# A change to a kernel

A Trainium2 kernel in Tile for eight cores. Each change is traced through the code before it is run; then its result is given, and at the end why.

## The inputs

From the reference program:

~~~python
kernel_name = 'mk_prb_d1_jaxref_r8_ec6bf3'
_drawn_inputs = setup_float32
def setup_float32(seed: int=0):
    np.random.seed(seed)
    _w = jnp.asarray
    def _L0_attn_setup():
        import jax, jax.numpy as jnp
        import numpy as np
        import math
        EMB = 128
        HEADS = 16
        B, S = (2, 256)
        key = jax.random.key(0)
        k_x, k_wq, k_bq, k_wu, k_bu = jax.random.split(key, 5)
        lim = 1.0 / math.sqrt(EMB)
        x = jax.random.normal(k_x, (B, S, EMB), dtype=jnp.float32)
        wq = jax.random.uniform(k_wq, (EMB, EMB), jnp.float32, -lim, lim)
        bq = jax.random.uniform(k_bq, (EMB,), jnp.float32, -lim, lim)
        wu = jax.random.uniform(k_wu, (EMB, EMB), jnp.float32, -lim, lim)
        bu = jax.random.uniform(k_bu, (EMB,), jnp.float32, -lim, lim)
        return {'x': x, 'wq': wq, 'bq': bq, 'wu': wu, 'bu': bu}
    _L0_attn_in = _L0_attn_setup()
    def _L0_ffn_setup():
        import jax, jax.numpy as jnp
        import numpy as np
        D_IN, D_HID = (128, 512)
        def _ternary(key, shape):
            return jax.random.randint(key, shape, -1, 2).astype(jnp.float32)
        def _tlin(x, w, s):
            return jnp.einsum('bsi,oi->bso', x, w) * s
        key = jax.random.key(0)
        ks = jax.random.split(key, 12)
        inv = lambda fan: 1.0 / np.sqrt(fan).astype(np.float32)
        return {'x': jax.random.normal(ks[0], (4, 256, D_IN), dtype=jnp.float32), 'w1_w': _ternary(ks[1], (D_HID, D_IN)), 'w1_s': jax.random.uniform(ks[2], (D_HID,), dtype=jnp.float32) * inv(D_IN), 'w2_w': _ternary(ks[3], (D_HID, D_IN)), 'w2_s': jax.random.uniform(ks[4], (D_HID,), dtype=jnp.float32) * inv(D_IN), 'h1_w': _ternary(ks[5], (D_HID, D_HID)), 'h1_s': jax.random.uniform(ks[6], (D_HID,), dtype=jnp.float32) * inv(D_HID), 'h2_w': _ternary(ks[7], (D_HID, D_HID)), 'h2_s': jax.random.uniform(ks[8], (D_HID,), dtype=jnp.float32) * inv(D_HID), 'w3_w': _ternary(ks[9], (D_IN, D_HID)), 'w3_s': jax.random.uniform(ks[10], (D_IN,), dtype=jnp.float32) * inv(D_HID)}
    _L0_ffn_in = _L0_ffn_setup()
    _d = {'L0_attn_x': _L0_attn_in['x'], 'L0_attn_wq': _L0_attn_in['wq'], 'L0_attn_bq': _L0_attn_in['bq'], 'L0_attn_wu': _L0_attn_in['wu'], 'L0_attn_bu': _L0_attn_in['bu'], 'L0_ffn_w1_w': _L0_ffn_in['w1_w'], 'L0_ffn_w1_s': _L0_ffn_in['w1_s'], 'L0_ffn_w2_w': _L0_ffn_in['w2_w'], 'L0_ffn_w2_s': _L0_ffn_in['w2_s'], 'L0_ffn_h1_w': _L0_ffn_in['h1_w'], 'L0_ffn_h1_s': _L0_ffn_in['h1_s'], 'L0_ffn_h2_w': _L0_ffn_in['h2_w'], 'L0_ffn_h2_s': _L0_ffn_in['h2_s'], 'L0_ffn_w3_w': _L0_ffn_in['w3_w'], 'L0_ffn_w3_s': _L0_ffn_in['w3_s']}
    _x0 = _d['L0_attn_x']
    _d['L0_attn_x'] = jax.random.normal(jax.random.fold_in(jax.random.key(0), 1), (32, 256, 128), dtype=_x0.dtype)
    del _x0
    return _d
def setup_float32(seed=0):
    import zlib
    import numpy as np
    out = dict(_drawn_inputs(seed))
    spreads = {}
    factors = {}
    for name, (base, spread) in spreads.items():
        noise = np.random.default_rng([zlib.crc32(name.encode()), seed]).standard_normal(out[name].shape)
        drawn = base * np.exp(spread * noise) if base else spread * noise
        out[name] = jnp.asarray(drawn.astype(out[name].dtype))
    for name, factor in factors.items():
        out[name] = (out[name] * factor).astype(out[name].dtype)
    return out
def setup_inputs():
    return {k: jnp.asarray(v).astype(jnp.bfloat16) for k, v in setup_float32(0).items()}
~~~

## The kernel

This version passes the check below.

~~~python
from contextlib import ExitStack
from concourse import mybir
from concourse.masks import make_identity
from concourse.replica_groups import get_cc_xor_peer_info
F32 = mybir.dt.float32
BF = mybir.dt.bfloat16
AF = mybir.ActivationFunctionType
OP = mybir.AluOpType
AX = mybir.AxisListType
ET = mybir.EngineType
def input_shard_spec():
    return {"L0_attn_x": (("core_a", "core_b", "hbm"), None, None)}
def kernel(tc, ins, outs):
    with ExitStack() as st:
        _body(tc, ins, outs, st)
def _body(tc, ins, outs, st):
    nc = tc.nc
    out = outs[0]
    x_d = ins["L0_attn_x"]
    sb = st.enter_context(tc.sbuf_pool(name="sb", bufs=1))
    pp = st.enter_context(tc.sbuf_pool(name="pp", bufs=3))
    early = st.enter_context(ExitStack())
    psS = early.enter_context(tc.psum_pool(name="psS", bufs=3))
    psM = early.enter_context(tc.psum_pool(name="psM", bufs=2))
    st.enter_context(tc.manual_schedule(engines={ET.PE, ET.Activation, ET.DVE, ET.SP, ET.Pool}))
    def sbt(name, shape, dt=BF):
        return sb.tile(shape, dt, name=name)
    def big():
        return psS.tile([128, 2, 512], F32, name="S")
    def bank():
        return psM.tile([128, 512], F32, name="M")
    cur = [None, 2]
    evac = []
    def flush():
        for f in evac:
            f()
        evac.clear()
        cur[1] = 2
    def slot():
        if cur[1] == 2:
            flush()
            cur[:] = bank(), 1
            return cur[0][:, 0:256]
        cur[1] = 2
        return cur[0][:, 256:512]
    def full():
        flush()
        return bank()
    xs = sbt("xs", [128, 4, 2, 128])
    xv = x_d.rearrange("b (p a) e -> p b a e", a=2)
    nc.sync.dma_start(out=xs[:, 0:2], in_=xv[:, 0:2])
    nc.scalar.dma_start(out=xs[:, 2:4], in_=xv[:, 2:4])
    zz = sbt("zz", [128, 512])
    nc.vector.memset(zz[:], 0.0)
    bq4 = sbt("bq4", [128, 16])
    nc.vector.memset(bq4[:], 0.0)
    eps = sbt("eps", [128, 1], F32)
    nc.vector.memset(eps[:], 1e-5)
    scr = sbt("scr", [128, 2], F32)
    nc.scalar.activation(out=scr[:, 0:1], in_=eps[:], func=AF.Sqrt)
    wqz = sbt("wqz", [128, 16, 32])
    nc.vector.memset(wqz[:], 0.0)
    wqn = sbt("wqn", [128, 128])
    nc.scalar.dma_start(out=wqn[:], in_=ins["L0_attn_wq"][:, :])
    def tload(name, kc, n):
        t = sbt(name + "_t", [128, kc, n])
        for ci in range(kc):
            nc.sync.dma_start_transpose(out=t[:, ci, :], in_=ins[name][:, 128 * ci:128 * ci + 128])
        return t
    def bload(name, n):
        t = sbt(name + "_b", [128, n])
        nc.sync.dma_start(out=t[:], in_=ins[name].rearrange("(o e) -> o e", o=1).to_broadcast([128, n]))
        return t
    w1b = bload("L0_ffn_w1_s", 512)
    w1r = tload("L0_ffn_w1_w", 1, 512)
    w2b = bload("L0_ffn_w2_s", 512)
    w2r = tload("L0_ffn_w2_w", 1, 512)
    h1b = bload("L0_ffn_h1_s", 512)
    h1r = tload("L0_ffn_h1_w", 4, 512)
    bub = bload("L0_attn_bu", 128)
    wun = sbt("wun", [128, 128])
    nc.sync.dma_start(out=wun[:], in_=ins["L0_attn_wu"][:, :])
    h2b = bload("L0_ffn_h2_s", 512)
    h2r = tload("L0_ffn_h2_w", 4, 512)
    s3b = bload("L0_ffn_w3_s", 128)
    w3r = tload("L0_ffn_w3_w", 4, 128)
    ident = sbt("ident", [128, 128])
    make_identity(nc, ident[:])
    I32 = sbt("I32", [128, 4, 8])
    nc.gpsimd.tensor_copy(I32[:], ident[:].rearrange("p (x q) -> p x q", x=4)[:, :, 0:8])
    bqT = ins["L0_attn_bq"].rearrange("(j d) -> d j", d=8)
    for r in range(4):
        nc.gpsimd.dma_start(out=bq4[32 * r:32 * r + 8, :], in_=bqT)
    w1T = sbt("w1T", [128, 1, 512])
    w2T = sbt("w2T", [128, 1, 512])
    h1T = sbt("h1T", [128, 4, 512])
    h2T = sbt("h2T", [128, 4, 512])
    w3T = sbt("w3T", [128, 4, 128])
    def wscale(o, i, b, ci):
        nc.gpsimd.tensor_tensor(out=o[:, ci], in0=i[:, ci], in1=b[:], op=OP.mult)
    wt = big()
    def warm(n):
        for _ in range(n):
            nc.tensor.matmul(wt[:, 0, :], lhsT=zz[:, 0:128], rhs=zz[:], start=True, stop=True, skip_group_check=True)
    st6 = sbt("st6", [128, 8, 6], F32)
    mv = sbt("mv", [128, 8, 2], F32)
    sd = sbt("sd", [128, 8], F32)
    rstd = sbt("rstd", [128, 8], F32)
    xn = sbt("xn", [128, 8, 128])
    xT = sbt("xT", [128, 1024])
    def stats(i):
        nc.vector.bn_stats(out=st6[:, i, :], in_=xs[:, i // 2, i % 2, :])
    def aggr(hf):
        for i in range(4 * hf, 4 * hf + 4):
            nc.vector.bn_aggr(out=mv[:, i, :], in_=st6[:, i, :])
    def rs(hf):
        s4 = slice(4 * hf, 4 * hf + 4)
        nc.vector.reciprocal(out=rstd[:, s4], in_=sd[:, s4])
    def sq(hf):
        s4 = slice(4 * hf, 4 * hf + 4)
        nc.scalar.activation(out=sd[:, s4], in_=mv[:, s4, 1], func=AF.Sqrt, bias=eps[:, 0:1])
    def nrm_v(i):
        nc.vector.tensor_scalar(out=xn[:, i, :], in0=xs[:, i // 2, i % 2, :], scalar1=mv[:, i, 0:1],
                                scalar2=rstd[:, i:i + 1], op0=OP.subtract, op1=OP.mult)
    def nrm_p(i):
        nc.gpsimd.tensor_scalar(out=xn[:, i, :], in0=xs[:, i // 2, i % 2, :], scalar1=mv[:, i, 0:1],
                                scalar2=rstd[:, i:i + 1], op0=OP.subtract, op1=OP.mult)
    def tr_mm(tv, srcs):
        for q, sr in enumerate(srcs):
            nc.tensor.transpose(tv[:, q * 128:q * 128 + 128], sr, ident[:])
    def bf(ap):
        return ap.bitcast(BF)
    wqt = bf(wt[:, 1, :])[:, 0:128]
    xc = bf(bank()[:])
    Vsb = sbt("Vsb", [128, 16, 2, 4, 9])
    wur = sbt("wur", [128, 2, 4, 2, 2, 8])
    resid = sbt("resid", [128, 8, 128], F32)
    res2 = sbt("res2", [128, 8, 128], F32)
    ones = sbt("ones", [128, 1])
    On = sbt("On", [128, 16, 4, 2, 2, 8])
    nc.gpsimd.memset(Vsb[:, :, :, :, 8:9], 1.0)
    nc.gpsimd.memset(ones[:], 1.0)
    warm(7)
    tr_mm(wqt, [wqn[:]])
    for i in range(4):
        stats(i)
    aggr(0)
    sq(0)
    nc.scalar.copy(wqz[:, :, 0:8], wqt.rearrange("p (j d) -> p j d", d=8))
    for i in range(4, 8):
        stats(i)
    rs(0)
    aggr(1)
    sq(1)
    nc.scalar.activation(out=scr[:, 1:2], in_=eps[:], func=AF.Exp)
    wscale(w1T, w1r, w1b, 0)
    for i in range(4):
        nrm_v(i)
    rs(1)
    nrm_p(7)
    nrm_v(4)
    warm(3)
    tr_mm(xc[:, 0:512], [xn[:, i, :] for i in range(4)])
    nc.vector.tensor_copy(xT[:, 0:512], xc[:, 0:512])
    nrm_v(5)
    nrm_v(6)
    wscale(w2T, w2r, w2b, 0)
    for ci in range(4):
        wscale(h1T, h1r, h1b, ci)
    nc.gpsimd.memset(On[:, :, :, 1], 0.0)
    def pool_late():
        wv = wun[:].rearrange("e (h b j d) -> e h j b d", h=2, b=4, j=2)
        for h in range(2):
            for jj in range(2):
                nc.gpsimd.tensor_copy(wur[:, jj, :, :, h], wv[:, h, jj].rearrange("e b (o d) -> e b o d", o=1).to_broadcast([128, 4, 2, 8]))
        nc.gpsimd.tensor_tensor(out=resid[:], in0=xs[:].rearrange("p b a e -> p (b a) e"),
                                in1=bub[:].rearrange("p (o e) -> p o e", o=1).to_broadcast([128, 8, 128]), op=OP.add)
    KX = sbt("KX", [128, 16, 16, 16])
    sil = sbt("sil", [128, 4, 1024])
    hT = sbt("hT", [128, 4, 1024])
    def q_mm(pv, y0, j0, n):
        for jj in range(n):
            for r in range(4):
                nc.tensor.matmul(pv[32 * r:32 * r + 32, jj].rearrange("k y (a q) -> k y a q", a=2), lhsT=wqz[:, j0 + jj, :],
                                 rhs=xT[:, 64 * y0:64 * y0 + 256].rearrange("k (a y r q) -> k r y a q", a=2, y=4, r=4)[:, r],
                                 start=True, stop=True, skip_group_check=True)
    def q_ev(pv, y0, ya, ny, j0, n):
        nc.vector.tensor_tensor(out=KX[:, y0 + ya:y0 + ya + ny, j0:j0 + n].rearrange("k y j q -> k j y q"), in0=pv[:, :, ya:ya + ny],
                                in1=bq4[:, j0:j0 + n].rearrange("k (j o q) -> k j o q", o=1, q=1).to_broadcast([128, n, ny, 16]), op=OP.add)
    def q_pair(k, jh):
        pv = full()[:].rearrange("k (j y q) -> k j y q", j=8, y=4)
        q_mm(pv, 4 * k, 8 * jh, 8)
        evac.append(lambda: q_ev(pv, 4 * k, 0, 4, 8 * jh, 8))
    def a_mm(u, ps):
        nc.tensor.matmul(ps, lhsT=w1T[:, 0, 128 * (u % 4):128 * (u % 4) + 128], rhs=xT[:, 512 * (u // 4):512 * (u // 4) + 512],
                         start=True, stop=True, skip_group_check=True)
    ths = {}
    def a_act(u, n, ps):
        t = ths[u] = sbt("th%d" % u, [128, n, 512], F32)
        nc.scalar.activation(out=t[:], in_=ps, func=AF.Tanh, scale=0.5)
    def a_ev(u, n, ps):
        for lo, m in ((u, min(n, 4 - u % 4)), (u + 4 - u % 4, n - (4 - u % 4))):
            if m > 0:
                nc.vector.scalar_tensor_tensor(out=sil[:, lo % 4:lo % 4 + m, 512 * (lo // 4):512 * (lo // 4) + 512], in0=ths[u][:, lo - u:lo - u + m],
                                               scalar=1.0, in1=ps[:, lo - u:lo - u + m], op0=OP.add, op1=OP.mult)
    def b_pair(k, h):
        cs = slice(256 * k, 256 * k + 256)
        ps = full()
        for i in range(2):
            c = 2 * h + i
            nc.tensor.matmul(ps[:, 256 * i:256 * i + 256], lhsT=w2T[:, 0, 128 * c:128 * c + 128], rhs=xT[:, cs],
                             start=True, stop=True, skip_group_check=True)
        evac.append(lambda: nc.vector.tensor_tensor(out=hT[:, 2 * h:2 * h + 2, cs], in0=ps[:].rearrange("p (c q) -> p c q", c=2),
                                                    in1=sil[:, 2 * h:2 * h + 2, cs], op=OP.mult))
    def v_piece(y4):
        ps = slot()
        for y in range(4):
            for h in range(2):
                o = (2 * y + h) * 32
                nc.tensor.matmul(ps[:, o:o + 32], lhsT=KX[:, y4 + y, 8 * h:8 * h + 8].rearrange("k j q -> k (j q)"),
                                 rhs=I32[:].rearrange("p x i -> p (x i)"), start=True, stop=True, skip_group_check=True)
        def ev():
            nc.vector.tensor_copy(Vsb[:, y4:y4 + 4, :, :, 0:8].rearrange("p y h x i -> p (y h x) i"),
                                  ps.rearrange("p (k i) -> p k i", i=8))
        evac.append(ev)
    SC = 1.0 / (128.0 ** 0.5)
    OT = sbt("OT", [128, 4, 16, 4, 8])
    rec = sbt("rec", [128, 16, 8], F32)
    okm = sbt("okm", [128, 16, 8])
    pre = sbt("pre", [128, 4, 1024])
    g1 = sbt("g1", [128, 4, 1024])
    g2 = sbt("g2", [128, 4, 1024])
    Ps = {}
    nxt = [None]
    def idle(n, w=512):
        if nxt[0] is None:
            nxt[0] = big()
        for _ in range(n):
            nc.tensor.matmul(nxt[0][:, 0, 0:w], lhsT=zz[:, 0:128], rhs=zz[:, 0:w], start=True, stop=True, skip_group_check=True)
    def fill(y, mid=None):
        Ss = [nxt[0] if nxt[0] is not None else big(), big()]
        nxt[0] = None
        for rp in range(2):
            for h in range(2):
                for r in (2 * rp, 2 * rp + 1):
                    nc.tensor.matmul(Ss[rp][:, r % 2, 256 * h:256 * h + 256],
                                     lhsT=KX[32 * r:32 * r + 32, y, 8 * h:8 * h + 8].rearrange("k j q -> k (j q)"),
                                     rhs=KX[32 * r:32 * r + 32, y].rearrange("k j q -> k (j q)"), start=True, stop=True, skip_group_check=True)
            if rp == 0 and mid:
                mid()
        P = pp.tile([128, 4, 2, 256], BF, name="P")
        Ps[y] = (P, Ss)
    def expo(y, rp):
        P, Ss = Ps[y]
        nc.scalar.activation(out=P[:, 2 * rp:2 * rp + 2].rearrange("p r h q -> p (r h q)"), in_=Ss[rp][:].rearrange("p r q -> p (r q)"),
                             func=AF.Exp, scale=SC)
    Oe = sbt("Oe", [128, 16, 72], F32)
    def av_mm(po, P, y):
        pov = po.rearrange("p (k i) -> p k i", i=9)
        for r in range(4):
            for hq in range(2):
                for h in range(2):
                    nc.tensor.matmul(pov[:, 2 * r + hq, :], lhsT=P[:, r, h, 128 * hq:128 * hq + 128],
                                     rhs=Vsb[:, y, h, r, :], start=h == 0, stop=h == 1, skip_group_check=True)
    def av(y):
        P, _ = Ps[y]
        ps = slot()
        av_mm(ps[:, 0:72], P, y)
        evac.append(lambda: nc.vector.tensor_copy(Oe[:, y, :], ps[:, 0:72]))
    def norm_a(y0, n, eng):
        pk = Oe[:, y0:y0 + n].rearrange("p y (s h i) -> p (y s) h i", s=4, h=2)
        rk = rec[:, y0:y0 + n].rearrange("p y (s h) -> p (y s) h", s=4)
        nc.vector.reciprocal(out=rk, in_=pk[:, :, :, 8])
        nc.vector.tensor_scalar(out=okm[:, y0:y0 + n].rearrange("p y (s h) -> p (y s) h", s=4), in0=pk[:, :, :, 8],
                                scalar1=1e30, scalar2=None, op0=OP.is_le)
        eng.tensor_tensor(out=On[:, y0:y0 + n, :, 0].rearrange("p y s h d -> p (y s) h d"), in0=pk[:, :, :, 0:8],
                          in1=rk.rearrange("p s (h o) -> p s h o", o=1).to_broadcast([128, 4 * n, 2, 8]), op=OP.mult)
    def norm_b(y0, n):
        nc.vector.transpose(out=OT[:, :, y0:y0 + n].rearrange("p k y r q -> p (y r) k q"),
                            in_=On[:, y0:y0 + n].rearrange("p y r z h d -> p (y r) (z h d)"))
    def h1_mm(ps, k, co):
        cs = slice(256 * k, 256 * k + 256)
        for ci in range(4):
            nc.tensor.matmul(ps, lhsT=h1T[:, ci, 128 * co:128 * co + 128], rhs=hT[:, ci, cs], start=ci == 0, stop=ci == 3, skip_group_check=True)
    def h1_piece(k, co):
        ps = slot()
        h1_mm(ps, k, co)
        evac.append(lambda: nc.vector.tensor_copy(pre[:, co, 256 * k:256 * k + 256], ps))
    def h1_pair(k, h):
        ps = full()
        for i in range(2):
            h1_mm(ps[:, 256 * i:256 * i + 256], k, 2 * h + i)
        evac.append(lambda: nc.vector.tensor_copy(pre[:, 2 * h:2 * h + 2, 256 * k:256 * k + 256], ps[:].rearrange("p (c q) -> p c q", c=2)))
    wuT = sbt("wuT", [128, 2, 128])
    def wu_tr():
        ps = slot()
        for k in range(2):
            nc.tensor.matmul(ps[:, k * 128:k * 128 + 128], lhsT=wur[:, k].rearrange("e b z h d -> e (b z h d)"), rhs=ident[:],
                             start=True, stop=True, skip_group_check=True)
        evac.append(lambda: nc.vector.tensor_copy(wuT[:], ps.rearrange("p (k e) -> p k e", k=2)))
    def wu_mm(k, ps):
        for a in range(2):
            for jj in range(2):
                nc.tensor.matmul(ps[:, 128 * a:128 * a + 128], lhsT=OT[:, 2 * jj + a, 4 * k:4 * k + 4].rearrange("p y r q -> p (y r q)"),
                                 rhs=wuT[:, jj, :], start=jj == 0, stop=jj == 1, skip_group_check=True)
        return lambda: nc.vector.tensor_tensor(out=res2[:, 2 * k:2 * k + 2], in0=ps.rearrange("p (a e) -> p a e", a=2),
                                               in1=resid[:, 2 * k:2 * k + 2], op=OP.add)
    def wu_piece(k):
        evac.append(wu_mm(k, slot()))
    a0 = bank()[:].rearrange("p (o q) -> p o q", o=1)
    a_mm(0, a0[:, 0])
    a_act(0, 1, a0)
    tq = big()
    q0 = tq[:].rearrange("k t (j y q) -> k (t j) y q", j=8, y=4)
    q_mm(q0, 0, 0, 16)
    q_ev(q0, 0, 0, 2, 0, 16)
    tr_mm(xc[:, 512:1024], [xn[:, i, :] for i in range(4, 8)])
    a12 = big()
    for u in (1, 2):
        a_mm(u, a12[:, u - 1, :])
    a_act(1, 2, a12[:])
    q_ev(q0, 0, 2, 2, 0, 16)
    nc.vector.tensor_copy(xT[:, 512:1024], xc[:, 512:1024])
    a_ev(1, 2, a12[:])
    a_ev(0, 1, a0)
    fill(0)
    L = lambda f, *a: (lambda: f(*a))
    H = [L(h1_piece, n // 4, n % 4) for n in range(16)]
    HH = [L(h1_pair, n // 2, n % 2) for n in range(8)]
    BB = [L(b_pair, n // 2, n % 2) for n in range(8)]
    QQ = [L(q_pair, n // 2, n % 2) for n in range(8)]
    V = [L(v_piece, 4 * k) for k in range(4)]
    W = [L(wu_piece, k) for k in range(4)]
    jobs = [[BB[0]],
            [QQ[2], BB[2]],
            [QQ[3], BB[1]],
            [H[0], BB[3]],
            [V[1], H[1]],
            [H[2], QQ[4]],
            [H[3], QQ[5]],
            [H[4], BB[4]],
            [V[2], H[5], BB[5]],
            [H[6], QQ[6]],
            [H[7], QQ[7]],
            [H[8], BB[6]],
            [V[3], H[9], BB[7]],
            [H[10], wu_tr],
            [H[11], W[0], W[1]],
            [H[12], W[2]]]
    X = {0: (3, 2), 3: (5, 2), 5: (7, 1)}
    JD = [2, 1, 1, 1, 0, 0, 0, 0, 0, 0, 0, 0, 0, 0, 1, 1]
    tanh = None
    for y in range(16):
        expo(y, 0)
        if tanh:
            tanh()
            tanh = None
        expo(y, 1)
        if y - 1 in X:
            a_ev(*X[y - 1], xps)
        pa = None
        if y in X:
            u, n = X[y]
            pa = big()[:, 0:n]
        if y == 0:
            dm = full()
            for _ in range(3):
                nc.tensor.matmul(dm[:], lhsT=zz[:, 0:128], rhs=zz[:], start=True, stop=True, skip_group_check=True)
            cur[:] = dm, 1
            V[0]()
            flush()
        if y + 1 < 16:
            idle(JD[y])
            fill(y + 1, (lambda: [a_mm(u + i, pa[:, i]) for i in range(n)]) if y in X else None)
        if y in X:
            xps = pa
            tanh = lambda u=u, n=n, pa=pa: a_act(u, n, pa)
        if y:
            av(y - 1)
        for j in jobs[y]:
            j()
        flush()
        if y and y % 4 == 0:
            norm_a(y - 4, 4, nc.gpsimd)
            pool_late() if y == 4 else None
        elif 4 < y < 11:
            i = (0, 1, 2, None, 3, 4)[y - 5]
            if i is not None and i < 4:
                wscale(h2T, h2r, h2b, i)
            elif i == 4:
                for ci in range(4):
                    wscale(w3T, w3r, s3b, ci)
        if y > 4 and y % 4 == 2:
            norm_b(y - 6, 4)
    av(15)
    H[13]()
    H[14]()
    H[15]()
    flush()
    norm_a(12, 4, nc.vector)
    norm_b(12, 4)
    early.close()
    psH = st.enter_context(tc.psum_pool(name="psH", bufs=3, reuse_waits="tile"))
    psY = st.enter_context(tc.psum_pool(name="psY", bufs=5, reuse_waits="tile"))
    def ybank():
        return psY.tile([128, 512], F32, name="Y")
    def cols(t, u):
        if u < 6:
            return t[:, :, 128 * u:128 * u + 128]
        return t[:, :, 768:1024].rearrange("p c (a q) -> p c a q", a=2)[:, :, :, 64 * (u - 6):64 * (u - 6) + 64]
    def gelu1(c0, n):
        nc.scalar.activation(out=g1[:, :, c0:c0 + n], in_=pre[:, :, c0:c0 + n], func=AF.Gelu, scale=0.5)
    for c0, n in ((0, 128), (128, 128), (256, 256), (512, 256), (768, 256)):
        gelu1(c0, n)
    Hs = {}
    Ys = {}
    def h2_mm(u):
        H = Hs[u] = psH.tile([128, 512], F32, name="H")
        rhs = cols(g1, u)
        for co in range(4):
            for ci in range(4):
                o = H[:, 128 * co:128 * co + 128]
                nc.tensor.matmul(o if u < 6 else o.rearrange("p (a q) -> p a q", a=2), lhsT=h2T[:, ci, 128 * co:128 * co + 128], rhs=rhs[:, ci],
                                 start=ci == 0, stop=ci == 3, skip_group_check=True)
        iv = H[:].rearrange("p (c q) -> p c q", c=4) if u < 6 else H[:].rearrange("p (c a q) -> p c a q", c=4, a=2)
        nc.scalar.activation(out=cols(g2, u), in_=iv, func=AF.Gelu)
    def fin(k):
        Y = ybank()
        if k < 3:
            Ys[k] = Y[:, 0:256].rearrange("p (a e) -> p a e", a=2)
            lts = [cols(g2, 2 * k + a) for a in range(2)]
        else:
            q = 64 * (k - 3)
            Ys[k] = Y[q:q + 64, 0:256].rearrange("p (a e) -> p a e", a=2)
            lts = [cols(g2, k + 3)[:, :, a] for a in range(2)]
        for a in range(2):
            for ci in range(4):
                nc.tensor.matmul(Ys[k][:, a], lhsT=lts[a][:, ci], rhs=w3T[:, ci, :], start=ci == 0, stop=ci == 3, skip_group_check=True)
    sok = sbt("sok", [1, 1], F32)
    bad = sbt("bad", [1, 1], mybir.dt.int32)
    h2_mm(0)
    h2_mm(1)
    h2_mm(2)
    okp = ybank()
    nc.tensor.matmul(okp[0:1, 0:128], lhsT=ones[:], rhs=okm[:].rearrange("p y k -> p (y k)"), start=True, stop=True, skip_group_check=True)
    nc.vector.tensor_reduce(out=sok[:], in_=okp[0:1, 0:128], axis=AX.X, op=OP.min)
    nc.vector.tensor_scalar(out=bad[:], in0=sok[:], scalar1=127.5, scalar2=None, op0=OP.is_lt)
    wu_mm(3, ybank()[:, 0:256])()
    h2_mm(3)
    fin(0)
    h2_mm(4)
    h2_mm(5)
    fin(1)
    h2_mm(6)
    fin(2)
    h2_mm(7)
    fin(3)
    fin(4)
    mrow = sbt("mrow", [128, 4, 2], F32)
    PF = sbt("PF", [128, 4, 2, 256])
    PT = sbt("PT", [128, 4, 2, 256])
    def exact():
        Z = [Hs[5], Hs[6], Hs[7]]
        for y in range(16):
            for r in range(4):
                S = Z[r % 3][:].rearrange("p (h q) -> p h q", h=2)
                m = mrow[:, r]
                for h in range(2):
                    nc.tensor.matmul(S[:, h], lhsT=KX[32 * r:32 * r + 32, y, 8 * h:8 * h + 8].rearrange("k j q -> k (j q)"),
                                     rhs=KX[32 * r:32 * r + 32, y].rearrange("k j q -> k (j q)"), start=True, stop=True, skip_group_check=True)
                nc.vector.tensor_reduce(out=m, in_=S, axis=AX.X, op=OP.max)
                nc.vector.tensor_scalar(out=m, in0=m, scalar1=-SC, scalar2=None, op0=OP.mult)
                for h in range(2):
                    nc.scalar.activation(out=PF[:, r, h], in_=S[:, h], func=AF.Exp, scale=SC, bias=m[:, h:h + 1])
            for t in range(2):
                tv = bf(Z[t][:])
                for r in range(2):
                    for hk in range(2):
                        for hq in range(2):
                            o = 512 * r + 256 * hk + 128 * hq
                            nc.tensor.transpose(tv[:, o:o + 128], PF[:, 2 * t + r, hq, 128 * hk:128 * hk + 128], ident[:])
                nc.vector.tensor_copy(PT[:, 2 * t:2 * t + 2].rearrange("p r h q -> p (r h q)"), tv)
            av_mm(Z[2][:, 0:72], PT, y)
            nc.vector.tensor_copy(Oe[:, y, :], Z[2][:, 0:72])
        norm_a(0, 16, nc.vector)
        norm_b(0, 16)
        for k in range(4):
            wu_mm(k, Z[k % 2][:, 0:256])()
    evs = [sbt("ev%d" % k, [128, 8, 256]) for k in range(4)]
    for e in evs:
        nc.gpsimd.memset(e[:, 1:8], 0.0)
    parts = [(0, 0, 128), (1, 0, 128), (2, 0, 128), (3, 0, 64), (3, 64, 64)]
    evk = [evs[b][q:q + n] for b, q, n in parts]
    ov = out.rearrange("(R b) (p a) e -> p R b (a e)", R=8, a=2)
    with tc.collective(replica_groups=[list(range(8))], shared_outs=[e[:] for e in evs], sems=5) as cc:
        cc.wait_entry_barrier(synchronizes=[e[:] for e in evs])
        unsafe = nc.values_load(bad[0:1, 0:1], min_val=0, max_val=1)
        with tc.If(unsafe > 0):
            exact()
        for k, (b, q, n) in enumerate(parts):
            nc.vector.tensor_tensor(out=evk[k][:, 0, :].rearrange("p (a e) -> p a e", a=2), in0=Ys[k], in1=res2[q:q + n, 2 * b:2 * b + 2], op=OP.add)
        for arm in tc.SwitchCoreId([ET.Pool, ET.SP], n=128):
            r = arm.logical % 8
            for k, (b, q, n) in enumerate(parts):
                if r == 0:
                    peers = [get_cc_xor_peer_info(arm.logical ^ i, i) for i in range(1, 8)]
                    cc.wait_inc(cc.sems[k], sum(bin(p.peer_dma_mask).count("1") for p in peers), acquire=[evk[k]])
                    nc.sync.dma_start(out=ov[q:q + n, :, b, :], in_=evk[k])
                else:
                    p = get_cc_xor_peer_info(arm.logical, r)
                    cc.remote_dma(evk[k][:, r, :], evk[k][:, 0, :], remote_sem=cc.sems[k], pid=p.peer_pid,
                                  routing_id=p.peer_routing_id, dma_engine_mask=p.peer_dma_mask)
~~~

## The check

Each version is built for the chip and then run in the instruction-level simulator with its race detector on. The run must end, and the outputs must be finite and agree with the reference within bounds. A version can fail by a data race, a semaphore race, a deadlock, NaN or inf, wrong values, a read of memory that it has not written, or a refusal by the build. The simulator fills memory that was never written with NaN and refuses most reads of bytes that still belong to an earlier tile. Tile gives a tile its slot at its first write; tiles of one tag take their slots in the order in which the code first writes them, while other ready work may be reordered; a deadlock over slots is found when the kernel is built. The race detector takes semaphore waits and drains, with what follows from them, as order. Queue order serves between TensorE's matmuls and transposes, except in the row-tile case below; on another engine it does not order a compute instruction's write after an earlier compute instruction's read, whatever the distance. It also counts as data races, when nothing orders them, two engines on one PSUM bank and 32-partition quadrant, reads included; two matmuls from different row tiles of one tiling mode into one bank and quadrant; and two Pool instructions in which different Q7 cores both read or both write the same 16 partitions, the cores being counted from each operand's start partition. A wait on an engine's compute instruction covers its earlier compute instructions. Most reads of SBUF or PSUM bytes last written under another tensor's name are refused, padding included.

## Change 1, to the kernel above

~~~diff
--- before.py
+++ after.py
@@ -237,30 +237,26 @@
             nxt[0] = big()
         for _ in range(n):
             nc.tensor.matmul(nxt[0][:, 0, 0:w], lhsT=zz[:, 0:128], rhs=zz[:, 0:w], start=True, stop=True, skip_group_check=True)
-    def fill(y, mid=None):
-        Ss = [nxt[0] if nxt[0] is not None else big(), big()]
+    def fill(y, h):
+        S = nxt[0] if nxt[0] is not None else big()
         nxt[0] = None
-        for rp in range(2):
-            for h in range(2):
-                for r in (2 * rp, 2 * rp + 1):
-                    nc.tensor.matmul(Ss[rp][:, r % 2, 256 * h:256 * h + 256],
-                                     lhsT=KX[32 * r:32 * r + 32, y, 8 * h:8 * h + 8].rearrange("k j q -> k (j q)"),
-                                     rhs=KX[32 * r:32 * r + 32, y].rearrange("k j q -> k (j q)"), start=True, stop=True, skip_group_check=True)
-            if rp == 0 and mid:
-                mid()
-        P = pp.tile([128, 4, 2, 256], BF, name="P")
-        Ps[y] = (P, Ss)
-    def expo(y, rp):
+        for r in range(4):
+            nc.tensor.matmul(S[:, r // 2, 256 * (r % 2):256 * (r % 2) + 256],
+                             lhsT=KX[32 * r:32 * r + 32, y, 8 * h:8 * h + 8].rearrange("k j q -> k (j q)"),
+                             rhs=KX[32 * r:32 * r + 32, y].rearrange("k j q -> k (j q)"), start=True, stop=True, skip_group_check=True)
+        if h == 0:
+            Ps[y] = pp.tile([128, 2, 4, 256], BF, name="P"), []
+        Ps[y][1].append(S)
+    def expo(y, h):
         P, Ss = Ps[y]
-        nc.scalar.activation(out=P[:, 2 * rp:2 * rp + 2].rearrange("p r h q -> p (r h q)"), in_=Ss[rp][:].rearrange("p r q -> p (r q)"),
-                             func=AF.Exp, scale=SC)
+        nc.scalar.activation(out=P[:, h].rearrange("p r q -> p (r q)"), in_=Ss[h][:].rearrange("p r q -> p (r q)"), func=AF.Exp, scale=SC)
     Oe = sbt("Oe", [128, 16, 72], F32)
     def av_mm(po, P, y):
         pov = po.rearrange("p (k i) -> p k i", i=9)
         for r in range(4):
             for hq in range(2):
                 for h in range(2):
-                    nc.tensor.matmul(pov[:, 2 * r + hq, :], lhsT=P[:, r, h, 128 * hq:128 * hq + 128],
+                    nc.tensor.matmul(pov[:, 2 * r + hq, :], lhsT=P[:, h, r, 128 * hq:128 * hq + 128],
                                      rhs=Vsb[:, y, h, r, :], start=h == 0, stop=h == 1, skip_group_check=True)
     def av(y):
         P, _ = Ps[y]
@@ -323,7 +319,8 @@
     nc.vector.tensor_copy(xT[:, 512:1024], xc[:, 512:1024])
     a_ev(1, 2, a12[:])
     a_ev(0, 1, a0)
-    fill(0)
+    fill(0, 0)
+    fill(0, 1)
     L = lambda f, *a: (lambda: f(*a))
     H = [L(h1_piece, n // 4, n % 4) for n in range(16)]
     HH = [L(h1_pair, n // 2, n % 2) for n in range(8)]
@@ -358,10 +355,9 @@
         expo(y, 1)
         if y - 1 in X:
             a_ev(*X[y - 1], xps)
-        pa = None
-        if y in X:
-            u, n = X[y]
-            pa = big()[:, 0:n]
+        nx = y < 15
+        late = nx and (y in X or y - 1 in X)
+        js = list(jobs[y])
         if y == 0:
             dm = full()
             for _ in range(3):
@@ -369,17 +365,32 @@
             cur[:] = dm, 1
             V[0]()
             flush()
-        if y + 1 < 16:
+        if y in X:
+            u, n = X[y]
+            xps = big()[:, 0:n]
+            if y:
+                for i in range(n):
+                    a_mm(u + i, xps[:, i])
+        if not late and nx:
             idle(JD[y])
-            fill(y + 1, (lambda: [a_mm(u + i, pa[:, i]) for i in range(n)]) if y in X else None)
-        if y in X:
-            xps = pa
-            tanh = lambda u=u, n=n, pa=pa: a_act(u, n, pa)
+            fill(y + 1, 0)
+            fill(y + 1, 1)
         if y:
             av(y - 1)
-        for j in jobs[y]:
+            js.pop(0)()
+        if late:
+            idle(JD[y])
+            fill(y + 1, 0)
+            if y == 0:
+                for i in range(n):
+                    a_mm(u + i, xps[:, i])
+        if y in X:
+            tanh = lambda u=u, n=n, ps=xps: a_act(u, n, ps)
+        for j in js:
             j()
         flush()
+        if late:
+            fill(y + 1, 1)
         if y and y % 4 == 0:
             norm_a(y - 4, 4, nc.gpsimd)
             pool_late() if y == 4 else None
@@ -458,7 +469,7 @@
     fin(4)
     mrow = sbt("mrow", [128, 4, 2], F32)
     PF = sbt("PF", [128, 4, 2, 256])
-    PT = sbt("PT", [128, 4, 2, 256])
+    PT = sbt("PT", [128, 2, 4, 256])
     def exact():
         Z = [Hs[5], Hs[6], Hs[7]]
         for y in range(16):
@@ -479,7 +490,7 @@
                         for hq in range(2):
                             o = 512 * r + 256 * hk + 128 * hq
                             nc.tensor.transpose(tv[:, o:o + 128], PF[:, 2 * t + r, hq, 128 * hk:128 * hk + 128], ident[:])
-                nc.vector.tensor_copy(PT[:, 2 * t:2 * t + 2].rearrange("p r h q -> p (r h q)"), tv)
+                nc.vector.tensor_copy(PT[:, :, 2 * t:2 * t + 2].rearrange("p h r q -> p r h q"), tv.rearrange("p (r h q) -> p r h q", r=2, h=2))
             av_mm(Z[2][:, 0:72], PT, y)
             nc.vector.tensor_copy(Oe[:, y, :], Z[2][:, 0:72])
         norm_a(0, 16, nc.vector)
~~~

### Trace

1. The hunks in order.
- Hunk 1a: `fill(y, h)` now fills one `big()` tile (tag `S`, `[128, 2, 512]` fp32, two PSUM banks) with four matmuls r = 0..3, into `S[:, r // 2, 256 * (r % 2):...]`. `P` becomes `[128, 2, 4, 256]`.
- Hunk 1b: `expo(y, h)` writes `P[:, h]` from `Ss[h]`; `av_mm` reads `P[:, h, r, ...]`.
- Hunk 2: `fill(0)` becomes `fill(0, 0)`, `fill(0, 1)`.
- Hunks 3 and 4: `late`, `nx`, `js`; the order of `big()`, `a_mm`, `idle`, `fill`, `av` and jobs changes (tag `S`, 3 slots; tag `M`, 2 slots).
- Hunks 5 and 6: `PT` becomes `[128, 2, 4, 256]`, and the copy from `tv` is re-indexed.

2. Banks and row tiles in `fill`, before the change. Each `S[:, t, :]` is 512 fp32 = 2048 bytes, one bank. The operands are `KX[32 * r:32 * r + 32, y, ...]`, so K = 32 and the start partition is 32r. The Trainium skill, "TensorE: Matmul & The Clock Gate", states that the row tile position follows the operands' start partition and that such matmuls run concurrently. So r names the row tile. `lhsT` has 8 × 16 = 128 columns, so the output covers 128 partitions, all four quadrants. The old target was `Ss[rp][:, r % 2, 256 * h:...]`: r = 0 in tile 0 bank 0, r = 1 in tile 0 bank 1, r = 2 in tile 1 bank 0, r = 3 in tile 1 bank 1. Each bank received one row tile only, once per h.

3. The same table after the change, for `fill(0, 0)`.
- r = 0: row tile at partition 0, bank `0 // 2` = 0, columns 0:256.
- r = 1: row tile at partition 32, bank 0, columns 256:512.
- r = 2: row tile at partition 64, bank 1, columns 0:256.
- r = 3: row tile at partition 96, bank 1, columns 256:512.

Do two row tiles now write one bank and quadrant? Yes: r = 0 and r = 1 share bank 0 on partitions 0..127, and r = 2 and r = 3 share bank 1. All four are K = 32, M = 128, so one tiling mode.

4. Does anything order r = 0 before r = 1? They are neighbours on the TensorE queue in `for r in range(4)`, with no instruction between them. Their columns are disjoint and both only read `KX`, so no data dependency joins them. A wait of r = 1 on a producer is no wait on r = 0: `KX[:, 0]` comes from `q_ev(q0, 0, 0, 2, 0, 16)`, a VectorE instruction that precedes both. Tile gives two TensorE instructions in one bank queue order only, and the check does not accept queue order across row tiles. `manual_schedule` fixes issue order and adds no semaphore in the printed lines. The Trainium skill, "PSUM — Partial Sum Buffer", states that different row tiles must not access one bank at the same time, that software has to synchronise them, and that such a pair raised the collision error when measured. The pair is an unordered same-bank write, present in `fill(0, 0)` and in all 32 calls of `fill`, on any schedule.

5. Could a deadlock over the three `S` slots stop the build first? Tiles in order of first write, each sure of a slot once the tile three places before and all earlier ones are released.
- Preamble: `wt`, `tq`, `a12`, S(0,0), S(0,1). S(0,0) follows `wt` (last read by `nc.scalar.copy(wqz...)`), S(0,1) follows `tq` (read by `q_ev`). Both readers are issued earlier.
- y = 0, late: `xps = big()` is declared, but `if y:` skips its write. `idle(2)` first writes S(1,0), which waits at the latest for a12, released by `a_ev(1, 2, ...)`. `a_mm` then writes `xps`, free after `expo(0, 0)`. `fill(1, 1)` needs S(0,1), free after `expo(0, 1)`.
- y = 1, late: live are S(1,0), x0, S(1,1). `expo(1, 0)`, tanh, `expo(1, 1)` and `a_ev` are all issued at the top. S(2,0) waits at the latest for S(1,0); S(2,1) at the latest for x0, released by `a_ev`.
- y = 2, not late: S(3,0) waits at the latest for S(1,1), S(3,1) for S(2,0); both read already.
- y = 3, late, `JD[3]` = 1: x3 needs S(2,1), S(4,0) needs S(3,0), S(4,1) needs S(3,1).
- y = 4: S(5,0) waits at the latest for x3, released by `a_ev(5, 2, xps)` at the top of y = 4; S(5,1) at the latest for S(4,0).
- y = 5: x5 waits at the latest for S(4,1), S(6,0) for S(5,0), S(6,1) for S(5,1). y = 6 repeats y = 4.
- y = 15: `nx` is false, no new tile.

Every release is issued before the write that needs it, so no cycle forms. With `JD[y]` = 0, `idle` still sets `nxt[0]`, and `fill` writes it.

6. Pool `pp`, 3 slots. P(y) is first written by `expo(y, 0)` and last read by `av(y)` in trip y + 1. P(3) needs P(0), read in trip 1. The size stays 2 × 4 × 256 × 2 = 4096 bytes.

7. Tag `M` and the jobs. For y ≥ 1 `av(y - 1)` and `js.pop(0)()` run, then the rest of `js`, then `flush()`. `fill` and `idle` call neither `slot()` nor `full()`, so the `M` sequence keeps its order. At y = 0 `js` holds `BB[0]` and runs in `for j in js`. Every list has at least one entry.

8. Reads of `KX`. `fill(y + 1, ...)` reads `KX[:, y + 1]`, all 16 j. Rows 4..7 come from `QQ[2]` (y = 1) and `QQ[3]` (y = 2), flushed before `fill(4, 0)` in y = 3. Rows 8..11 come from `QQ[4]` (y = 5) and `QQ[5]` (y = 6), before `fill(8, 0)` in y = 7. Rows 12..15 come from y = 9 and 10, before y = 11. The `fill` calls moved only later within a trip, so these reads find written bytes.

9. `xps` and `tanh`. `a_ev(*X[y - 1], xps)` stands above the reassignment, and trips 1, 4, 6 are not in `X`, so it sees the right tile. The lambda binds `ps=xps`. At y = 0, u = 3, n = 2, and `a_mm(4, ...)` reads `xT[:, 512:1024]`, copied in the preamble.

10. Layout. S(y,h) flattened is bank × 512 + 256 (r % 2) + q = 256 r + q, which matches `P[:, h]` as `(r q)`. `av_mm` pairs `P[:, h, r]` with `Vsb[:, y, h, r, :]`. All `fill` matmuls are `start=True, stop=True`, so a cleared written-bit loses no sum. In `exact`, `tv` offset is 512 r + 256 hk + 128 hq, read as `(r h q)`, and lands in `PT[:, hk, 2t + r]`, which `av_mm` reads the same way. The values would be consistent.

11. Weighing. Steps 5 to 10 show no slot cycle, no unwritten read and no index fault, so the build should succeed. The fault of steps 3 and 4 is certain on every schedule and is met at `fill(0, 0)`, before the main loop: the matmuls for r = 0 and r = 1, from row tiles 0 and 32, write bank 0 of one `S` tile with nothing but queue order between them. The forecast is a data race reported on that PSUM bank.

Verdict before the run: it fails with a data race (chance of passing: 4 in 100).

### Result

The version failed with a data race.

~~~text
concourse.bass_interp.WorkerRaceCondition: Worker process crashed during simulation: 1 (exit code 1), 2 (exit code 1), 3 (exit code 1), 4 (exit code 1), 5 (exit code 1), 6 (exit code 1), 7 (exit code 1), 8 (exit code 1)
Worker 1 raised bass_rust.PsumBankConflict: PSUM bank conflict (core 0): PE WRITE(S_335) and the earlier PE WRITE(S_335) both use PSUM bank 0, partitions 0-31, and nothing orders them: the earlier instruction is PE instruction #174 and engine PE is only synchronized with PE instructions through #160. PSUM collision: two Tensor Engine matmuls from different row tiles (stationary operands at SBUF partitions 0 and 32, tiling mode 32x128) write the same PSUM bank quadrant (partitions 0-127 and 0-127) without ordering. The PE array runs different row tiles of one tiling mode concurrently; on trn2 t [cut]
Prior Instruction I-336 :  PE Matmult out=[dt.float32@S_335_set:[[1024, 128], [1, 256]]] in=[dt.bfloat16@KX_241_set:[[4096, 32], [1, 256]], dt.bfloat16@KX_241_set:[[4096, 32], [1, 128]]] start_tensor_calc=True stop_tensor_calc=True tile_size=(32, 128) tile_position=(0, 0) ldweights=False  layer=timed_kernel
Current Instruction I-337 :  PE Matmult out=[dt.float32@S_335_set+256:[[1024, 128], [1, 256]]] in=[dt.bfloat16@KX_241_set+131072:[[4096, 32], [1, 256]], dt.bfloat16@KX_241_set+131072:[[4096, 32], [1, 128]]] start_tensor_calc=True stop_tensor_calc=True tile_size=(32, 128) tile_position=(32, 0) ldweights=False  layer=timed_kernel
Prior Instruction Traceback:
File "kernel.py", line 15, in kernel
_body(tc, ins, outs, st)
File "kernel.py", line 322, in _body
fill(0, 0)
File "kernel.py", line 244, in fill
nc.tensor.matmul(S[:, r // 2, 256 * (r % 2):256 * (r % 2) + 256],
~~~

## Trying a fix

Step 3 of the trace found the fault: I-336 and I-337 are its r = 0 and r = 1, whose 32x128 tiles at SBUF partitions 0 and 32 write bank 0 of S_335, the second at +256. The message is cut. A repair has to keep one row tile per bank. With 128 output columns each, four r need four banks, so a two-bank tile can hold only two r, with both h.

~~~diff
--- before.py
+++ after.py
@@ -238,17 +238,19 @@
         for _ in range(n):
             nc.tensor.matmul(nxt[0][:, 0, 0:w], lhsT=zz[:, 0:128], rhs=zz[:, 0:w], start=True, stop=True, skip_group_check=True)
-    def fill(y, h):
+    def fill(y, rp):
         S = nxt[0] if nxt[0] is not None else big()
         nxt[0] = None
-        for r in range(4):
-            nc.tensor.matmul(S[:, r // 2, 256 * (r % 2):256 * (r % 2) + 256],
-                             lhsT=KX[32 * r:32 * r + 32, y, 8 * h:8 * h + 8].rearrange("k j q -> k (j q)"),
-                             rhs=KX[32 * r:32 * r + 32, y].rearrange("k j q -> k (j q)"), start=True, stop=True, skip_group_check=True)
-        if h == 0:
+        for h in range(2):
+            for r in (2 * rp, 2 * rp + 1):
+                nc.tensor.matmul(S[:, r % 2, 256 * h:256 * h + 256],
+                                 lhsT=KX[32 * r:32 * r + 32, y, 8 * h:8 * h + 8].rearrange("k j q -> k (j q)"),
+                                 rhs=KX[32 * r:32 * r + 32, y].rearrange("k j q -> k (j q)"), start=True, stop=True, skip_group_check=True)
+        if rp == 0:
             Ps[y] = pp.tile([128, 2, 4, 256], BF, name="P"), []
         Ps[y][1].append(S)
-    def expo(y, h):
+    def expo(y, rp):
         P, Ss = Ps[y]
-        nc.scalar.activation(out=P[:, h].rearrange("p r q -> p (r q)"), in_=Ss[h][:].rearrange("p r q -> p (r q)"), func=AF.Exp, scale=SC)
+        nc.scalar.activation(out=P[:, :, 2 * rp:2 * rp + 2].rearrange("p h r q -> p r h q"),
+                             in_=Ss[rp][:].rearrange("p r (h q) -> p r h q", h=2), func=AF.Exp, scale=SC)
     Oe = sbt("Oe", [128, 16, 72], F32)
     def av_mm(po, P, y):
~~~

Each bank of an S tile now receives one r, once per h, so no two row tiles meet in it. The two-call fills, their late places and the h-major P and PT stay. Tile counts and sizes are unchanged, so the slot order of step 5 still holds. The exponent writes a strided output of shape 128, 2, 2, 256, which matches its input. What remains is a fault hidden behind the first, in the moved fills or in that access pattern; that seems unlikely. Chance of passing: 88 in 100.

The patched version passed the check.

The pass confirms that one row tile per bank removes the collision, and that the re-indexed `expo` gives correct values; it does not show that the guarded `exact` ran, and no chip ran it. The patch cures the fault without added waits. It gives up the split by h, while the late second fill stays. The cause's "128 output columns each" should read 256 columns on 128 partitions; the 128 are stationary columns. Its "has to keep one row tile per bank" is too strict: ordering the writes of the two row tiles by synchronisation would also remove the race.

## Why change 1 failed

The deciding rule is in the message and in the Trainium skill, "PSUM — Partial Sum Buffer": different row tiles must not write one bank and quadrant at once, and software has to order them. Disjoint columns do not help. The earlier `Ss[rp][:, r % 2, ...]` gave each bank one row tile, so queue order served.

A chip would be harmed (not run): that page reports error 1004, measured at 4 or more fp32 columns per matmul.

The trace in hindsight. Steps 3 and 4 decided it: the bank table, and the finding that only queue order joins the pair. The failing version reached the simulator, so its build found no slot cycle, as step 5 foresaw; the patched version, with the same tile counts, also ran to its end. Step 4's remark on `manual_schedule` rested on builder behaviour that is not printed; the message confirms for the reported pair that nothing orders it. The r = 2, r = 3 conflict in bank 1 was not reached in the failing run, and the patch removes it too.

To carry over. When a change moves the PSUM targets of matmuls whose operands start at different 32-partition offsets, tabulate bank against row tile for each matmul. A bank and quadrant written from two row tiles of one tiling mode needs synchronisation between the writes, even where the columns are disjoint; giving each row tile its own bank avoids the need.
